# A change to a kernel

A Trainium2 kernel in Tile for eight cores. Each change is traced through the code before it is run; then its result is given, and at the end why.

## The inputs

From the reference program:

~~~python
kernel_name = 'mk_recurrent_d1_jaxref_r8_38261d'
~~~

The reference program's inputs, by name, type and shape, before any split over the cores:

~~~text
L0_attn_x: bfloat16 [16, 256, 128]
L0_attn_W_el: bfloat16 [128, 24]
L0_attn_b_el: bfloat16 [24]
L0_attn_W_le: bfloat16 [24, 128]
L0_attn_b_le: bfloat16 [128]
L0_ffn_router_w: bfloat16 [64, 128]
L0_ffn_e_bias: bfloat16 [64]
L0_ffn_Wg: bfloat16 [64, 128, 64]
L0_ffn_Wu: bfloat16 [64, 128, 64]
L0_ffn_Wd: bfloat16 [64, 64, 128]
L0_ffn_SWg: bfloat16 [128, 128]
L0_ffn_SWu: bfloat16 [128, 128]
L0_ffn_SWd: bfloat16 [128, 128]
~~~

## The kernel

This version passes the check below.

~~~python
import ml_dtypes
import numpy as np
import concourse.bass as bass
import concourse.tile as tile
from concourse import mybir
from concourse.libnrt import PhysicalAddress, get_dma_mask_from_physical, logical_to_physical_core_id
F32 = mybir.dt.float32
BF16 = mybir.dt.bfloat16
ACTF = mybir.ActivationFunctionType
ALU = mybir.AluOpType
AX = mybir.AxisListType
T = 512
NCH = 4
PARTS = [(0, 256), (256, 384), (384, 512)]
NH = len(PARTS)
NB = 4
EB = 64 // NB
Q = 128 // EB
JJ = 64 // Q
_A = np.array([[1, 1, 1, 0, 1, 1, 1, 0, 0, 0, 1, 1], [1, 1, 0, 1, 1, 1, 0, 0, 0, 1, 1, 0], [1, 0, 1, 1, 1, 0, 0, 0, 1, 1, 0, 1], [0, 1, 1, 1, 0, 0, 0, 1, 1, 0, 1, 1], [0, 0, 0, 0, 1, 1, 1, 1, 1, 1, 1, 1], [1, 1, 1, 1, 0, 0, 0, 0, 0, 0, 0, 0], [0, 0, 0, 0, 1, 1, 1, 1, 0, 0, 0, 0], [1, 1, 0, 0, 1, 1, 0, 0, 1, 1, 0, 0], [1, 0, 1, 0, 1, 0, 1, 0, 1, 0, 1, 0], [0, 1, 0, 1, 0, 1, 0, 1, 0, 1, 0, 1], [1, 0, 0, 1, 1, 0, 0, 1, 1, 0, 0, 1], [0, 1, 1, 0, 0, 1, 1, 0, 0, 1, 1, 0]], dtype=np.float32)
def input_shard_spec():
    return {"L0_attn_x": (("core_a", "core_b", "hbm"), None, None)}
def _constants():
    n = np.arange(128)
    rows = []
    weight = []
    kk = []
    for k in range(65):
        rows.append(np.cos(2 * np.pi * k * n / 128))
        weight.append(0.0 if k == 0 else 1.0 if k == 64 else 2.0)
        kk.append(k / 128)
    for k in range(1, 64):
        rows.append(np.sin(2 * np.pi * k * n / 128))
        weight.append(2.0)
        kk.append(k / 128)
    basis = np.stack(rows)
    scaled = -basis * (np.array(weight) / 128)[:, None]
    ka = np.array(kk) + 1e-8
    c1 = np.stack([1 + 0.5 * ka, -1 - 0.1 * ka**2], 1)
    c2 = np.stack([ka - np.pi, np.pi / 2 + ka], 1)
    sgn = np.tile(np.array([[0.2, -0.2]]), (128, 1))
    scs = np.array([2, 4, 8, 16, 32])
    lx = np.log(scs.astype(np.float64))
    den = 5 * np.sum(lx * lx) - np.sum(lx) ** 2
    ws = -(5 * lx - np.sum(lx)) / den
    k1 = np.arange(1024).reshape(128, 8) + 1
    dl = np.where(k1 > 1, np.log(k1) - np.log(np.maximum(k1 - 1, 1)), 0.0)
    wk = ws[None, :, None] * dl[:, None, :]
    parts = dict(
        kvals=k1,
        wk=wk.reshape(128, 40),
        c1=c1,
        c2=c2,
        sgn=sgn,
        basisT=basis.T,
        basis=basis,
        scaled=scaled,
    )
    off, o = {}, 0
    for k, v in parts.items():
        off[k] = (o, v.shape[1])
        o += v.shape[1]
    cm = np.concatenate(list(parts.values()), 1).astype(np.float32)
    ht = np.zeros((128, 12))
    ht[:24, :12] = np.concatenate([_A.T, np.eye(12)], axis=1).T
    rep = np.zeros((128, 64, Q))
    rep[np.arange(64), np.arange(64), :] = 1.0
    cb = np.concatenate([ht, rep.reshape(128, -1)], 1).astype(ml_dtypes.bfloat16)
    return cm, off, cb
class Kernel:
    def __init__(self, tc, ins, outs):
        self.tc, self.ins, self.out = tc, ins, outs[0]
        nc = self.nc = tc.nc
        self.spare = True
        self.V, self.S, self.G, self.PE = nc.vector, nc.scalar, nc.gpsimd, nc.tensor
    def run(self):
        tc = self.tc
        with (
            tc.tile_pool(name="const", bufs=1) as self.cp,
            tc.tile_pool(name="rot", bufs=6) as self.rp,
            tc.psum_pool(name="ps", bufs=1) as self.pp,
            tc.psum_pool(name="pgu", bufs=5) as self.pgu,
            tc.psum_pool(name="pa", bufs=1) as self.pa,
        ):
            every = self.every = self.cp.tile([128, 8, T], BF16, name="every")
            dall = self.dall = self.cp.tile([128, 8, 1], F32, name="dall")
            self.zz = self.cp.tile([128, 256], BF16, name="zz")
            self.V.memset(self.zz[:], 0.0)
            self.V.memset(every[:, 1:8, :], 0.0)
            self.acc = [self.pa.tile([128, 256], F32, name=f"acc{f}", tag=f"acc{f}") for f in range(2)]
            with tc.collective(replica_groups=[list(range(8))], shared_outs=[every[:], dall[:]], sems=NH + 1) as cc:
                self.cc = cc
                self.load()
                with tc.manual_schedule(engines={mybir.EngineType.PE, mybir.EngineType.DVE, mybir.EngineType.Activation, mybir.EngineType.Pool, mybir.EngineType.SP}):
                    self.norm()
                    self.experts()
    def sb(self, shape, dt, name):
        return self.cp.tile(shape, dt, name=name)
    def ps(self, shape, dt, name):
        return self.pp.tile(shape, dt, name=name, tag="ps")
    def gu(self, shape, dt, name):
        self.ngu = getattr(self, "ngu", -6) + 1
        if self.spare and self.ngu > 0 and self.ngu % 6 == 0:
            return self.ps(shape, dt, name)
        return self.pgu.tile(shape, dt, name=name, tag="gu")
    def K(self, name, p=128):
        o, w = self.co[name]
        return self.cst[:p, o : o + w]
    def load(self):
        nc, ins, G, S = self.nc, self.ins, self.G, self.S
        x = ins["L0_attn_x"]
        cm, self.co, cb = _constants()
        idn = nc.inline_tensor(np.eye(128).astype(ml_dtypes.bfloat16), "idn")
        cmain = nc.inline_tensor(cm, "cmain")
        cbf = nc.inline_tensor(cb, "cbf")
        sb = self.sb
        self.ident = sb([128, 128], BF16, "ident")
        self.x8 = sb([8, 128], BF16, "x8")
        self.rw = sb([64, 128], BF16, "rw")
        self.xr = sb([128, 2, 128], BF16, "xr")
        self.xs = sb([128, NCH, 128], BF16, "xs")
        self.cst = sb([128, cm.shape[1]], F32, "cst")
        self.bf = sb([128, cb.shape[1]], BF16, "bf")
        self.wel = sb([128, 24], F32, "wel")
        self.nbel = sb([128, 24], F32, "nbel")
        self.ebias = sb([128, 64], F32, "ebias")
        self.wle = sb([128, 128], BF16, "wle")
        self.wg = [sb([128, EB, 64], BF16, f"wg{b}") for b in range(NB)]
        self.wu = [sb([128, EB, 64], BF16, f"wu{b}") for b in range(NB)]
        self.wd = [sb([128, JJ, 128], BF16, f"wd{b}") for b in range(NB)]
        self.swg = sb([128, 128], BF16, "swg")
        self.swu = sb([128, 128], BF16, "swu")
        self.swd = sb([128, 128], BF16, "swd")
        def lw(q, b, k):
            es = slice(b * EB, (b + 1) * EB)
            if k == "d":
                q.dma_start(out=self.wd[b][:], in_=ins["L0_ffn_Wd"][es].rearrange("e (q j) h -> (e q) j h", q=Q))
            else:
                t, n = (self.wg, "L0_ffn_Wg") if k == "g" else (self.wu, "L0_ffn_Wu")
                q.dma_start(out=t[b][:], in_=ins[n][es].rearrange("e h i -> h e i"))
        q, a = nc.sync, nc.scalar
        xflat = x[:, :, :].rearrange("b s h -> (b s) h")
        q.dma_start(out=self.xs[:], in_=xflat.rearrange("(p c) h -> p c h", c=NCH))
        a.dma_start(out=self.ident[:], in_=idn[:, :])
        q.dma_start(out=self.rw[:], in_=ins["L0_ffn_router_w"][:, :])
        G.dma_start(out=self.x8[:], in_=x[0, 0:8, :])
        G.dma_start(out=self.ebias[:], in_=ins["L0_ffn_e_bias"][:].unsqueeze(0).to_broadcast([128, 64]))
        G.dma_start(out=self.wel[:], in_=ins["L0_attn_W_el"][:, :])
        G.dma_start(out=self.nbel[:], in_=ins["L0_attn_b_el"][:].unsqueeze(0).to_broadcast([128, 24]))
        q.dma_start(out=self.swg[:], in_=ins["L0_ffn_SWg"][:, :])
        q.dma_start(out=self.swu[:], in_=ins["L0_ffn_SWu"][:, :])
        lw(q, 0, "g")
        lw(q, 0, "u")
        q.dma_start(out=self.cst[:], in_=cmain[:, :])
        q.dma_start(out=self.bf[:], in_=cbf[:, :])
        q.dma_start(out=self.swd[:], in_=ins["L0_ffn_SWd"][:, :])
        lw(q, 0, "d")
        for k in "gud":
            lw(q, 1, k)
        for b in (2, 3):
            for k in "gud":
                lw(q, b, k)
    def chunk(self, t, c):
        if c < 2:
            return t[:, c * 128 : (c + 1) * 128]
        return t[:, 256:512].rearrange("h (f c p) -> h c f p", f=2, c=2)[:, c - 2]
    def warm(self, n=1):
        for _ in range(n):
            self.PE.matmul(self.acc[0][:, 0:256], lhsT=self.zz[:, 0:128], rhs=self.zz[:], start=True, stop=True)
    def split3(self, E, src, out, tmp):
        E.tensor_copy(out[0], src)
        E.tensor_tensor(tmp, src, out[0], ALU.subtract)
        E.tensor_copy(out[1], tmp)
        E.tensor_tensor(out[2], tmp, out[1], ALU.subtract)
    def norm(self):
        V, S, G, PE, sb, ps = self.V, self.S, self.G, self.PE, self.sb, self.gu
        xs, ident = self.xs, self.ident
        bits = self.bits = sb([128, NCH, 128], BF16, "bits")
        ones = sb([128, 128], BF16, "ones16")
        V.memset(ones[:], 1.0)
        self.onesf = sb([128, 128], F32, "onesf")
        G.memset(self.onesf[:], 1.0)
        st = sb([128, NCH, 6], F32, "st")
        mv = sb([128, NCH, 2], F32, "mv")
        rs = self.rs = sb([128, NCH], F32, "rs")
        st8 = sb([8, 6], F32, "st8")
        mv8 = sb([8, 2], F32, "mv8")
        rs8 = sb([8, 2], F32, "rs8")
        V.memset(rs8[:], -0.5)
        acc8 = sb([8, 5], F32, "acc8")
        cnt8 = sb([8, 5], F32, "cnt8")
        V.memset(acc8[:], 0.0)
        V.memset(cnt8[:], 0.0)
        ebh = self.ebh = sb([128, 64], F32, "ebh")
        G.tensor_scalar(ebh[:], self.ebias[:], 0.5, None, ALU.add)
        G.memset(bits[:], 0.0)
        G.memset(bits[:, :, 24:25], 1.0)
        G.memset(self.wle[:], 0.0)
        S.preload_act_table(ACTF.Sqrt)
        pxt = ps([128, NCH, 128], BF16, "pxt")
        xt = self.xt = sb([128, NCH, 128], BF16, "xt")
        self.warm(10)
        for c in range(NCH):
            PE.transpose(pxt[:, c, :], xs[:, c, :], ident[:])
        for c in range(NCH):
            V.bn_stats(st[:, c, :], xs[:, c, :])
        for c in range(NCH):
            V.bn_aggr(mv[:, c, :], st[:, c, :])
        prw = ps([128, 64], BF16, "prw")
        PE.transpose(prw[:], self.rw[:], ident[0:64, 0:64])
        rwt = sb([128, 64], BF16, "rwt")
        S.copy(xt[:], pxt[:])
        V.tensor_scalar(rs[:], mv[:, :, 1], 1e-5, None, ALU.add)
        S.activation(rs[:], rs[:], ACTF.Sqrt)
        S.copy(rwt[:], prw[:])
        S.preload_act_table(ACTF.Silu)
        V.bn_stats(st8[:], self.x8[:])
        V.bn_aggr(mv8[:], st8[:])
        G.tensor_scalar(mv8[:, 1:2], mv8[:, 1:2], 1e-5, None, ALU.add)
        G.tensor_tensor(rs8[:, 0:1], mv8[:, 1:2], rs8[:, 1:2], ALU.pow)
        self.warm(4)
        pws = ps([128, 64], F32, "pws")
        PE.matmul(pws[:], lhsT=ones[:], rhs=rwt[:], start=True, stop=True)
        nws = sb([128, 64], F32, "nws")
        plg = ps([128, NCH, 64], F32, "plg")
        for c in range(NCH):
            PE.matmul(plg[:, c, :], lhsT=xt[:, c, :], rhs=rwt[:], start=True, stop=True)
        self.warm()
        lg = sb([128, NCH, 64], F32, "lg")
        xn = sb([128, NCH, 128], BF16, "xn")
        pxb = ps([128, T], BF16, "pxb")
        rsh = sb([128, NCH], F32, "rsh")
        th = self.th = sb([128, NCH, 64], F32, "th")
        xb = self.xb = sb([128, T], BF16, "xb")
        xn8 = self.xn8 = sb([8, 128], F32, "xn8")
        def logit(c):
            V.scalar_tensor_tensor(lg[:, c, :], nws[:], mv[:, c, 0:1], plg[:, c, :], ALU.mult, ALU.add)
            S.activation(th[:, c, :], lg[:, c, :], ACTF.Tanh, scale=rsh[:, c : c + 1])
        V.reciprocal(rs[:], rs[:])
        for c in range(NCH):
            V.tensor_scalar(xn[:, c, :], xs[:, c, :], mv[:, c, 0:1], rs[:, c : c + 1], ALU.subtract, ALU.mult)
            PE.transpose(self.chunk(pxb, c), xn[:, c, :], ident[:])
            if c == 1:
                V.tensor_scalar(nws[:], pws[:], -1.0, None, ALU.mult)
                V.tensor_scalar(rsh[:], rs[:], 0.5, None, ALU.mult)
        self.warm(5)
        logit(0)
        V.tensor_copy(xb[:], pxb[:])
        for c in range(1, NCH):
            logit(c)
        V.tensor_scalar(xn8[:], self.x8[:], mv8[:, 0:1], rs8[:, 0:1], ALU.subtract, ALU.mult)
        sc = self.sc = sb([128, NCH, 64], F32, "sc")
        G.tensor_scalar(sc[:], th[:], 0.5, 0.5, ALU.mult, ALU.add)
        G.tensor_scalar(self.nbel[:], self.nbel[:], -1.0, None, ALU.mult)
        self.acc8, self.cnt8 = acc8, cnt8
        self.box = [(1, 4), (1, 16), (1, 64), (2, 128), (8, 128)]
        self.junk = [sb([8, 128], F32, f"junk{k}") for k in range(5)]
    def route(self, fill):
        V, S, G, PE, sb, ps = self.V, self.S, self.G, self.PE, self.sb, self.gu
        th = self.th
        sc = self.sc
        sfc = sb([128, NCH, 8, 8], F32, "sfc")
        V.scalar_tensor_tensor(sfc[:].rearrange("p c g k -> p c (g k)"), th[:], 0.5, self.ebh[:].unsqueeze(1).to_broadcast([128, NCH, 64]), ALU.mult, ALU.add)
        fill()
        a = sfc[:].rearrange("p c g k -> p (c g) k")
        NG = NCH * 8
        h1 = sb([128, NG, 4], F32, "h1")
        l1 = sb([128, NG, 4], F32, "l1")
        V.tensor_tensor(h1[:], a[:, :, 0:4], a[:, :, 4:8], ALU.max)
        V.tensor_tensor(l1[:], a[:, :, 0:4], a[:, :, 4:8], ALU.min)
        fill()
        h2 = sb([128, NG, 2], F32, "h2")
        m2 = sb([128, NG, 2], F32, "m2")
        l2 = sb([128, NG, 2], F32, "l2")
        V.tensor_tensor(h2[:], h1[:, :, 0:2], h1[:, :, 2:4], ALU.max)
        V.tensor_tensor(m2[:], h1[:, :, 0:2], h1[:, :, 2:4], ALU.min)
        V.tensor_tensor(l2[:], l1[:, :, 0:2], l1[:, :, 2:4], ALU.max)
        fill()
        V.tensor_tensor(l2[:], l2[:], m2[:], ALU.max)
        fill()
        h3 = sb([128, NG, 1], F32, "h3")
        m3 = sb([128, NG, 1], F32, "m3")
        l3 = sb([128, NG, 1], F32, "l3")
        V.tensor_tensor(h3[:], h2[:, :, 0:1], h2[:, :, 1:2], ALU.max)
        V.tensor_tensor(m3[:], h2[:, :, 0:1], h2[:, :, 1:2], ALU.min)
        V.tensor_tensor(l3[:], l2[:, :, 0:1], l2[:, :, 1:2], ALU.max)
        fill()
        V.tensor_tensor(l3[:], l3[:], m3[:], ALU.max)
        fill()
        gs = sb([128, NCH, 8], F32, "gs")
        V.tensor_tensor(gs[:].rearrange("p c (g o) -> p (c g) o", o=1), h3[:], l3[:], ALU.add)
        fill()
        g8 = sb([128, NCH, 8], F32, "g8")
        for c in range(NCH):
            V.max(g8[:, c, :], gs[:, c, :])
        fill()
        V.memset(g8[:, :, 4:8], 3e38)
        fill()
        gr = sb([128, NCH, 8], F32, "gr")
        for c in range(NCH):
            V.match_replace(gr[:, c, :], g8[:, c, :], gs[:, c, :], -1e30)
        fill()
        mk = sb([128, NCH, 64], F32, "mk")
        V.scalar_tensor_tensor(
            mk[:].rearrange("p c (g k) -> p (c g) k", k=8),
            gr[:].rearrange("p c (g o) -> p (c g) o", o=1).to_broadcast([128, NG, 8]),
            -1e30, a, ALU.is_equal, ALU.mult,
        )
        fill()
        e8 = sb([128, NCH, 8], F32, "e8")
        rp = sb([128, NCH, 64], F32, "rp")
        ws = sb([128, NCH, 64], F32, "ws")
        sm = sb([128, NCH], F32, "sm")
        cf = sb([128, NCH, 64], BF16, "cf")
        c64 = [sb([64, T // 2], BF16, f"c64{h}") for h in range(2)]
        ct01 = sb([128, 2, T // 2], BF16, "ct01")
        self.ct = [[ct01[:, b, :] if h == 0 and b < 2 else sb([128, T // 2], BF16, f"ct{h}{b}")[:] for b in range(NB)] for h in range(2)]
        for h in range(2):
            cs = slice(2 * h, 2 * h + 2)
            for c in (2 * h, 2 * h + 1):
                V.max(e8[:, c, :], mk[:, c, :])
            for c in (2 * h, 2 * h + 1):
                V.match_replace(rp[:, c, :], e8[:, c, :], mk[:, c, :], -1e30)
            for c in (2 * h, 2 * h + 1):
                V.scalar_tensor_tensor(ws[:, c, :], rp[:, c, :], -1e30, sc[:, c, :], ALU.is_equal, ALU.mult, accum_out=sm[:, c : c + 1])
            fill()
            V.tensor_scalar(sm[:, cs], sm[:, cs], 1e-20, 0.4, ALU.add, ALU.mult)
            fill()
            V.reciprocal(sm[:, cs], sm[:, cs])
            fill()
            V.tensor_tensor(cf[:, cs, :], ws[:, cs, :], sm[:, cs].unsqueeze(2).to_broadcast([128, 2, 64]), ALU.mult)
        yield
        for h in range(2):
            pct = ps([64, T // 2], BF16, "pct")
            for c in range(2):
                o = pct[:].rearrange("e (f c p) -> e c f p", f=2, c=2)[:, c] if h else pct[:, c * 128 : (c + 1) * 128]
                PE.transpose(o, cf[:, 2 * h + c, :], self.ident[:])
            S.copy(c64[h][:], pct[:])
            if h == 0:
                yield
                pcr = ps([128, 2, T // 2], F32, "pcr")
                for b in range(2):
                    PE.matmul(pcr[:, b, :], lhsT=self.bf[0:64, 12 + 128 * b : 140 + 128 * b], rhs=c64[h][:], start=True, stop=True)
                V.tensor_copy(ct01[:], pcr[:])
            for b in range(2 - 2 * h, NB):
                self.nc.sync.dma_start(out=self.ct[h][b], in_=c64[h][b * EB : (b + 1) * EB, :].unsqueeze(1).to_broadcast([EB, Q, T // 2]))
            if h:
                nc, ins = self.nc, self.ins
                nc.sync.dma_start(out=self.wle[0:24, :], in_=ins["L0_attn_W_le"][:, :])
                nc.sync.dma_start(out=self.wle[24:25, :], in_=ins["L0_attn_b_le"][:].unsqueeze(0))
                xv = self.ins["L0_attn_x"][:, :, :].rearrange("b s h -> (b s) h").rearrange("(f p c) h -> p f c h", f=2, c=NCH)
                for c in range(2):
                    self.nc.sync.dma_start(out=self.xr[c * 64 : c * 64 + 64], in_=xv[:, :, 2 + c, :])
            yield
    def prefix(self):
        V, PE, sb, ps = self.V, self.PE, self.sb, self.ps
        for s, (n, w) in enumerate(self.box):
            V.scalar_tensor_tensor(
                self.junk[s][0:n, 0:w], self.xn8[0:n, 0:w], 4.0 ** -(s + 1), self.onesf[0:n, 0:w], ALU.mult, ALU.mult,
                accum_out=self.acc8[0:n, s : s + 1],
            )
            yield
        pmean = self.acc[1][0:8, 0:5]
        PE.matmul(pmean, lhsT=self.onesf[0:8, 0:8], rhs=self.acc8[:], start=True, stop=True)
        yield
        yield
        yield
        yield
        yield
        mean8 = sb([8, 5], F32, "mean8")
        V.tensor_copy(mean8[:], pmean)
        yield
        for s, (n, w) in enumerate(self.box):
            V.scalar_tensor_tensor(
                self.junk[s][0:n, 0:w], self.xn8[0:n, 0:w], mean8[0:n, s : s + 1], self.onesf[0:n, 0:w], ALU.is_gt, ALU.mult,
                accum_out=self.cnt8[0:n, s : s + 1],
            )
            if s > 2:
                yield
    def steps(self):
        V, S, G, PE, sb, ps, K = self.V, self.S, self.G, self.PE, self.sb, self.ps, self.K
        xn8, ident, bf, cc = self.xn8, self.ident, self.bf, self.cc
        pBW = self.acc[1][:, 32:56]
        PE.matmul(pBW, lhsT=K("basisT"), rhs=self.wel[:], start=True, stop=True)
        BW = sb([128, 24], F32, "BW")
        S.copy(BW[:], pBW)
        yield 7
        pcnt = self.acc[1][:, 64:69]
        PE.matmul(pcnt, lhsT=self.onesf[0:8, :], rhs=self.cnt8[:], start=True, stop=True)
        yield 7.5
        cge = sb([128, 5, 8], F32, "cge")
        V.tensor_tensor(cge[:], pcnt.unsqueeze(2).to_broadcast([128, 5, 8]), K("kvals").unsqueeze(1).to_broadcast([128, 5, 8]), ALU.is_ge)
        yield 8
        dpart = sb([128, 1], F32, "dpart")
        junk2 = sb([128, 40], F32, "junk2")
        V.scalar_tensor_tensor(
            junk2[:], cge[:].rearrange("p s k -> p (s k)"), 1.0, K("wk"), ALU.mult, ALU.mult, accum_out=dpart[:],
        )
        yield 9.5
        pd = ps([128, 1], F32, "pd")
        PE.matmul(pd[:], lhsT=self.onesf[:], rhs=dpart[:], start=True, stop=True)
        yield 10
        Dm = sb([128, 1], F32, "Dm")
        V.tensor_scalar(Dm[:], pd[:], 1.0, 2.0, ALU.max, ALU.min)
        inc = cc.remote_dma_broadcast_einops(self.dall[:], Dm[:], remote_sem=cc.sems[NH], repeat="R p f -> S p R f")
        yield 13
        cc.wait_inc(cc.sems[NH], inc, acquire=[self.dall[:]])
        yield 13.5
        D = self.dall[:, 0, :]
        ar = sb([128, 2], F32, "ar")
        V.scalar_tensor_tensor(ar[:], K("sgn"), D, K("c1"), ALU.mult, ALU.add)
        V.scalar_tensor_tensor(ar[:], ar[:], D, K("c2"), ALU.mult, ALU.add)
        yield 14
        sn = sb([128, 2], F32, "sn")
        S.activation(sn[:], ar[:], ACTF.Sin)
        yield 15
        R = sb([128, 1], F32, "R")
        V.tensor_tensor(R[:], sn[:, 0:1], sn[:, 1:2], ALU.mult)
        br = sb([128, 128], F32, "br")
        V.tensor_scalar(br[:], K("scaled"), R[:], None, ALU.mult)
        yield 17
        pM = ps([128, 24], F32, "pM")
        PE.matmul(pM[:], lhsT=br[:], rhs=BW[:], start=True, stop=True)
        M3 = sb([128, 3, 24], BF16, "M3")
        mt = sb([128, 24], F32, "mt")
        V.tensor_copy(M3[:, 0, :], pM[:])
        V.tensor_tensor(mt[:], pM[:], M3[:, 0, :], ALU.subtract)
        V.tensor_copy(M3[:, 1, :], mt[:])
        V.tensor_tensor(M3[:, 2, :], mt[:], M3[:, 1, :], ALU.subtract)
        yield 18
        pC = ps([128, 128], F32, "pC")
        PE.matmul(pC[:], lhsT=br[:], rhs=K("basis"), start=True, stop=True)
        Cb = sb([128, 128], BF16, "Cb")
        S.copy(Cb[:], pC[:])
        yield 19
        plat = ps([128, NCH, 24], F32, "plat")
        for c in range(NCH):
            for k in range(3):
                PE.matmul(plat[:, c, :], lhsT=self.xt[:, c, :], rhs=M3[:, k, :], start=k == 0, stop=k == 2)
        yield 19
        bits = self.bits
        for c in range(NCH):
            V.scalar_tensor_tensor(bits[:, c, 0:24], plat[:, c, :], self.rs[:, c : c + 1], self.nbel[:], ALU.mult, ALU.is_gt)
        yield 21
        pb = ps([24, T], BF16, "pb")
        for c in range(NCH):
            PE.transpose(pb[:, c * 128 : (c + 1) * 128], bits[:, c, 0:24], ident[:])
        bt = sb([24, T], BF16, "bt")
        S.copy(bt[:], pb[:])
        yield 22.5
        psyn = ps([128, NCH, 12], F32, "psyn")
        for c in range(NCH):
            PE.matmul(psyn[:, c, :], lhsT=bt[:, c * 128 : (c + 1) * 128], rhs=bf[0:24, 0:12], start=True, stop=True)
        yield 22.5
        syn = sb([128, NCH, 12], F32, "syn")
        V.tensor_scalar(syn[:], psyn[:], 0.5, None, ALU.is_gt)
        wt = sb([128, NCH], F32, "wt")
        V.tensor_reduce(wt[:], syn[:], AX.X, ALU.add)
        fix = sb([128, NCH, 12], BF16, "fix")
        V.scalar_tensor_tensor(fix[:], wt[:].unsqueeze(2).to_broadcast([128, NCH, 12]), 3.5, syn[:], ALU.is_lt, ALU.mult)
        V.tensor_tensor(bits[:, :, 0:12], bits[:, :, 0:12], fix[:], ALU.not_equal)
        yield 24
        pb2 = ps([128, T], BF16, "pb2")
        for c in range(NCH):
            PE.transpose(self.chunk(pb2, c), bits[:, c, :], ident[:])
        bt2 = sb([128, T], BF16, "bt2")
        S.copy(bt2[:], pb2[:])
        yield 25.5
        pss = ps([128, T], F32, "pss")
        for f, (lo, hi) in enumerate(PARTS):
            for l, r, go in ((Cb, self.xb, True), (self.wle, bt2, False)):
                l, r = l[:], r[:, lo:hi]
                if f:
                    l, r = r, l
                PE.matmul(pss[:, lo:hi], lhsT=l, rhs=r, start=go, stop=not go)
        sT = self.sT = sb([128, T], BF16, "sT")
        S.copy(sT[:], pss[:])
        yield 100
    def experts(self):
        V, S, G, PE, sb, rp = self.V, self.S, self.G, self.PE, self.sb, self.rp
        acc = self.acc
        units = [("s", [0], 0, T)]
        for lo, hi in PARTS:
            k = 512 // (hi - lo)
            units += [(b, list(range(j, j + k)), lo, hi) for b in range(NB) for j in range(0, JJ, k)]
        n = len(units)
        nd = [0] * NH
        total = 1 + NB * JJ
        early = 8
        sT, uT, tT, hT = {}, {}, {}, {}
        def gate(i):
            b, js, lo, hi = units[i]
            w, m = hi - lo, len(js)
            g = self.gu([128, m * w], F32, "g")
            up = self.gu([128, m * w], F32, "u")
            for wt, sw, o in ((self.wg, self.swg, g), (self.wu, self.swu, up)):
                for k, j in enumerate(js):
                    lhs = sw[:] if b == "s" else wt[b][:].rearrange("h e (q j) -> h (e q) j", j=JJ)[:, :, j]
                    PE.matmul(o[:, k * w : (k + 1) * w], lhsT=lhs, rhs=self.xb[:, lo:hi], start=True, stop=True)
            s = rp.tile([128, m * w], BF16, name="s", tag="s", bufs=10)
            S.activation(s[:], g[:], ACTF.Silu)
            if i < 9 or i % 2 or i == n - 1:
                uc = rp.tile([128, m * w], BF16, name="uc", tag="uc", bufs=10)
                S.copy(uc[:], up[:])
                up = uc
            sT[i], uT[i] = s, up
        def prod(E, i):
            if i:
                t = rp.tile(list(sT[i].shape), BF16, name="t", tag="t", bufs=14)
            else:
                t = sb(list(sT[i].shape), BF16, "tsh")
            E.tensor_tensor(t[:], uT[i][:], sT[i][:], ALU.mult)
            tT[i] = t
        def coef(E, i):
            b, js, lo, hi = units[i]
            w, m = hi - lo, len(js)
            t = tT[i]
            if b == "s":
                hT[i] = t
                return
            h = rp.tile([128, m * w], BF16, name="h", tag="h", bufs=12)
            E.tensor_tensor(
                h[:].rearrange("p (k t) -> p k t", k=m), t[:].rearrange("p (k t) -> p k t", k=m),
                (self.ct[1][b][:, lo - 256 : hi - 256] if lo else self.ct[0][b]).unsqueeze(1).to_broadcast([128, m, w]), ALU.mult,
            )
            hT[i] = h
        def part(a, h, w):
            nd[a] += 1
            l, r = (w, h) if a == 0 else (h, w)
            PE.matmul(acc[a][:, 0 : PARTS[a][1] - PARTS[a][0]] if a == 0 else acc[a][:, 0:128], lhsT=l, rhs=r, start=nd[a] == 1, stop=nd[a] == total)
        def shared(a):
            part(a, hT[0][:, PARTS[a][0] : PARTS[a][1]], self.swd[:])
        def down(i):
            b, js, lo, hi = units[i]
            w = hi - lo
            if b == "s":
                shared(0)
                shared(1)
                return
            a = PARTS.index((lo, hi))
            if a == 2 and len(acc) == 2:
                acc.append(self.pa.tile([128, 256], F32, name="acc2", tag="acc0"))
                shared(2)
            for k, j in enumerate(js):
                part(a, hT[i][:, k * w : (k + 1) * w], self.wd[b][:, j, :])
        pre = self.prefix()
        route = self.route(lambda: next(pre, None))
        warm = self.warm
        for i in range(5):
            gate(i)
            prod(G, i)
            warm(2)
        next(route)
        for i in range(5, 7):
            gate(i)
            if i < 6:
                prod(G, i)
            warm(2)
        warm(2)
        steps = self.steps()
        at = next(steps)
        next(route)
        pool_h = [i for i in range(1, n - 2) if i % 8 in (0, 2, 3, 5, 6)]
        dve_h = [i for i in range(1, n) if i not in pool_h]
        ndown = 0
        def drain():
            nonlocal ndown
            down(ndown)
            ndown += 1
        def event(x):
            nonlocal at
            while at <= x:
                at = next(steps)
        coef(V, 0)
        done = False
        for i in range(7, n + 6):
            if i < n:
                gate(i)
            if i in (7, 8):
                next(route)
            if i == 8:
                self.spare = False
                warm()
                warm()
            if i == 7:
                prod(V, 6)
            if early <= i <= n:
                prod(V, i - 1)
            event(i)
            quota = 2
            while dve_h and dve_h[0] <= i - 2 and quota:
                coef(V, dve_h.pop(0))
                quota -= 1
            while pool_h and pool_h[0] <= i - 2:
                coef(G, pool_h.pop(0))
                if i < 20:
                    break
            event(i + 0.5)
            quota = 0 if i < 9 else 2 if i - ndown > 8 else 1
            while quota and ndown < n - 1 and ndown in hT:
                drain()
                quota -= 1
            if i == 26:
                fin = self.final(0, acc[0])
                next(fin)
            if i == 28:
                next(fin)
            if i == 32:
                self.gather(0)
            if ndown > 24 and i > 31 and not done:
                done = True
                self.last(1, acc[1])
        while ndown < n:
            drain()
        self.gather(1)
        self.last(2, acc[2])
        self.gather(2)
    def final(self, a, acc):
        V, S, PE, sb, ps, q = self.V, self.S, self.PE, self.sb, self.ps, self.nc.sync
        lo, hi = PARTS[a]
        nch = (hi - lo) // 128
        cs = slice(lo // 128, hi // 128)
        gT = sb([128, hi - lo], BF16, f"gT{a}")
        S.activation(gT[:], acc[:], ACTF.Silu)
        fT = sb([128, hi - lo], BF16, f"fT{a}")
        V.tensor_tensor(fT[:], gT[:], self.sT[:, lo:hi], ALU.mult)
        yield
        pf = ps([128, nch, 128], BF16, "pf")
        for c in range(nch):
            PE.transpose(pf[:, c, :], fT[:, c * 128 : (c + 1) * 128], self.ident[:])
        res = sb([128, nch, 128], BF16, f"res{a}")
        V.tensor_tensor(res[:], pf[:], self.xs[:, cs, :], ALU.add)
        resf = res[:].rearrange("p c h -> p (c h)")
        self.ov = self.out[:, :, :].rearrange("b s h -> (b s) h").rearrange("(r p c) h -> p r (c h)", r=8, p=128)
        q.dma_start(out=self.ov[:, 0, lo:hi], in_=resf)
        self.send(a, [(slice(0, 128), slice(lo, hi), resf)])
        yield
    def last(self, a, acc):
        S, sb = self.S, self.sb
        E = self.G if a == 1 else self.V
        lo, hi = PARTS[a]
        g = sb([128, 128], BF16, f"g{a}")
        S.activation(g[:], acc[:, 0:128], ACTF.Silu)
        f = sb([128, 128], BF16, f"f{a}")
        E.tensor_tensor(f[:], g[:], self.sT[:, lo:hi], ALU.mult)
        res = sb([128, 128], BF16, f"res{a}")
        E.tensor_tensor(res[:], f[:], self.xr[:, a - 1, :], ALU.add)
        rows = self.rows(a)
        pieces = [(rows, slice((2 + c) * 128, (3 + c) * 128), res[c * 64 : c * 64 + 64, :]) for c in range(2)]
        self.send(a, pieces)
        for r, cols, t in pieces:
            self.nc.sync.dma_start(out=self.ov[r, 0, cols], in_=t)
    def rows(self, a):
        return slice(64 * a - 64, 64 * a) if a else slice(0, 128)
    def cols(self, a):
        return slice(256, 512) if a else slice(0, 256)
    def send(self, a, pieces):
        tc, cc = self.tc, self.cc
        for arm in tc.SwitchCoreId([mybir.EngineType.Pool]):
            base = arm.logical - arm.logical % 8
            rank = arm.logical % 8
            dst = PhysicalAddress.from_phys(logical_to_physical_core_id(base, arm.node_id_4), node_id=arm.node_id_4)
            if rank == 0:
                if a == 0:
                    cc.wait_entry_barrier(synchronizes=[self.every[:, :, 0:256]])
                continue
            for rows, cols, t in pieces:
                cc.remote_dma(
                    self.every[rows, rank, cols], t, remote_sem=cc.sems[a],
                    pid=dst.pnc, routing_id=dst.rid,
                    dma_engine_mask=get_dma_mask_from_physical(arm.pa.phys, dst.phys),
                )
    def gather(self, a):
        tc, cc = self.tc, self.cc
        rows, cols = self.rows(a), self.cols(a)
        for arm in tc.SwitchCoreId([mybir.EngineType.Pool]):
            base = arm.logical - arm.logical % 8
            if arm.logical != base:
                continue
            dst = PhysicalAddress.from_phys(logical_to_physical_core_id(base, arm.node_id_4), node_id=arm.node_id_4)
            n = 0
            for r in range(1, 8):
                src = logical_to_physical_core_id(base + r, arm.node_id_4)
                n += bin(get_dma_mask_from_physical(src, dst.phys)).count("1")
            cc.wait_inc(cc.sems[a], n * (2 if a else 1), acquire=[self.every[rows, :, cols]])
        self.nc.sync.dma_start(out=self.ov[rows, 1:8, cols], in_=self.every[rows, 1:8, cols])
def kernel(tc, ins, outs):
    Kernel(tc, ins, outs).run()
~~~

## The check

Each version is built for the chip and then run in the instruction-level simulator with its race detector on. The run must end, and the outputs must be finite and agree with the reference within bounds. A version can fail by a data race, a semaphore race, a deadlock, NaN or inf, wrong values, a read of memory that it has not written, or a refusal by the build. The simulator fills memory that was never written with NaN and refuses most reads of bytes that still belong to an earlier tile. Tile gives a tile its slot at its first write; tiles of one tag take their slots in the order in which the code first writes them, while other ready work may be reordered; a deadlock over slots is found when the kernel is built. The race detector takes semaphore waits and drains, with what follows from them, as order. Queue order serves between TensorE's matmuls and transposes, except in the row-tile case below; on another engine it does not order a compute instruction's write after an earlier compute instruction's read, whatever the distance. It also counts as data races, when nothing orders them, two engines on one PSUM bank and 32-partition quadrant, reads included; two matmuls from different row tiles of one tiling mode into one bank and quadrant; and two Pool instructions in which different Q7 cores both read or both write the same 16 partitions, the cores being counted from each operand's start partition. A wait on an engine's compute instruction covers its earlier compute instructions. Most reads of SBUF or PSUM bytes last written under another tensor's name are refused, padding included.

## Change 1, to the kernel above

~~~diff
--- before.py
+++ after.py
@@ -1,3 +1,4 @@
+from contextlib import ExitStack
 import ml_dtypes
 import numpy as np
 import concourse.bass as bass
@@ -71,17 +72,16 @@
     def __init__(self, tc, ins, outs):
         self.tc, self.ins, self.out = tc, ins, outs[0]
         nc = self.nc = tc.nc
-        self.spare = True
         self.V, self.S, self.G, self.PE = nc.vector, nc.scalar, nc.gpsimd, nc.tensor
     def run(self):
         tc = self.tc
         with (
             tc.tile_pool(name="const", bufs=1) as self.cp,
             tc.tile_pool(name="rot", bufs=6) as self.rp,
-            tc.psum_pool(name="ps", bufs=1) as self.pp,
-            tc.psum_pool(name="pgu", bufs=5) as self.pgu,
             tc.psum_pool(name="pa", bufs=1) as self.pa,
+            ExitStack() as self.stack,
         ):
+            self.wide(True)
             every = self.every = self.cp.tile([128, 8, T], BF16, name="every")
             dall = self.dall = self.cp.tile([128, 8, 1], F32, name="dall")
             self.zz = self.cp.tile([128, 256], BF16, name="zz")
@@ -96,13 +96,25 @@
                     self.experts()
     def sb(self, shape, dt, name):
         return self.cp.tile(shape, dt, name=name)
+    def wide(self, on):
+        self.stack.close()
+        self.is_wide = on
+        pool = lambda name, bufs: self.stack.enter_context(self.tc.psum_pool(name=name, bufs=bufs))
+        if on:
+            self.pw = pool("pw", 3)
+        else:
+            self.pp, self.pgu = pool("ps", 1), pool("pgu", 5)
     def ps(self, shape, dt, name):
         return self.pp.tile(shape, dt, name=name, tag="ps")
     def gu(self, shape, dt, name):
-        self.ngu = getattr(self, "ngu", -6) + 1
-        if self.spare and self.ngu > 0 and self.ngu % 6 == 0:
-            return self.ps(shape, dt, name)
-        return self.pgu.tile(shape, dt, name=name, tag="gu")
+        if not self.is_wide:
+            return self.pgu.tile(shape, dt, name=name, tag="gu")
+        t = self.pw.tile([128, 1024], F32, name=name, tag="wide")
+        size = int(np.prod(shape[1:]))
+        t = t[0 : shape[0], 0 : size if dt == F32 else size // 2]
+        if dt != F32:
+            t = t.bitcast(dt)
+        return t.rearrange("p (c k) -> p c k", c=shape[1]) if len(shape) == 3 else t
     def K(self, name, p=128):
         o, w = self.co[name]
         return self.cst[:p, o : o + w]
@@ -206,23 +218,23 @@
             V.bn_stats(st[:, c, :], xs[:, c, :])
         for c in range(NCH):
             V.bn_aggr(mv[:, c, :], st[:, c, :])
-        prw = ps([128, 64], BF16, "prw")
-        PE.transpose(prw[:], self.rw[:], ident[0:64, 0:64])
+        prw = self.acc[1][:, 0:32].bitcast(BF16)
+        PE.transpose(prw, self.rw[:], ident[0:64, 0:64])
         rwt = sb([128, 64], BF16, "rwt")
         S.copy(xt[:], pxt[:])
         V.tensor_scalar(rs[:], mv[:, :, 1], 1e-5, None, ALU.add)
         S.activation(rs[:], rs[:], ACTF.Sqrt)
-        S.copy(rwt[:], prw[:])
+        S.copy(rwt[:], prw)
         S.preload_act_table(ACTF.Silu)
         V.bn_stats(st8[:], self.x8[:])
         V.bn_aggr(mv8[:], st8[:])
         G.tensor_scalar(mv8[:, 1:2], mv8[:, 1:2], 1e-5, None, ALU.add)
         G.tensor_tensor(rs8[:, 0:1], mv8[:, 1:2], rs8[:, 1:2], ALU.pow)
         self.warm(4)
-        pws = ps([128, 64], F32, "pws")
-        PE.matmul(pws[:], lhsT=ones[:], rhs=rwt[:], start=True, stop=True)
+        plg = ps([128, NCH + 1, 64], F32, "plg")
+        pws = plg[:, NCH, :]
+        PE.matmul(pws, lhsT=ones[:], rhs=rwt[:], start=True, stop=True)
         nws = sb([128, 64], F32, "nws")
-        plg = ps([128, NCH, 64], F32, "plg")
         for c in range(NCH):
             PE.matmul(plg[:, c, :], lhsT=xt[:, c, :], rhs=rwt[:], start=True, stop=True)
         self.warm()
@@ -241,7 +253,7 @@
             V.tensor_scalar(xn[:, c, :], xs[:, c, :], mv[:, c, 0:1], rs[:, c : c + 1], ALU.subtract, ALU.mult)
             PE.transpose(self.chunk(pxb, c), xn[:, c, :], ident[:])
             if c == 1:
-                V.tensor_scalar(nws[:], pws[:], -1.0, None, ALU.mult)
+                V.tensor_scalar(nws[:], pws, -1.0, None, ALU.mult)
                 V.tensor_scalar(rsh[:], rs[:], 0.5, None, ALU.mult)
         self.warm(5)
         logit(0)
@@ -486,29 +498,40 @@
         n = len(units)
         nd = [0] * NH
         total = 1 + NB * JJ
-        early = 8
         sT, uT, tT, hT = {}, {}, {}, {}
+        def fill(o, wt, sw, i):
+            b, js, lo, hi = units[i]
+            w = hi - lo
+            for k, j in enumerate(js):
+                lhs = sw[:] if b == "s" else wt[b][:].rearrange("h e (q j) -> h (e q) j", j=JJ)[:, :, j]
+                PE.matmul(o[:, k * w : (k + 1) * w], lhsT=lhs, rhs=self.xb[:, lo:hi], start=True, stop=True)
         def gate(i):
-            b, js, lo, hi = units[i]
-            w, m = hi - lo, len(js)
-            g = self.gu([128, m * w], F32, "g")
-            up = self.gu([128, m * w], F32, "u")
-            for wt, sw, o in ((self.wg, self.swg, g), (self.wu, self.swu, up)):
-                for k, j in enumerate(js):
-                    lhs = sw[:] if b == "s" else wt[b][:].rearrange("h e (q j) -> h (e q) j", j=JJ)[:, :, j]
-                    PE.matmul(o[:, k * w : (k + 1) * w], lhsT=lhs, rhs=self.xb[:, lo:hi], start=True, stop=True)
-            s = rp.tile([128, m * w], BF16, name="s", tag="s", bufs=10)
+            g = self.gu([128, 512], F32, "g")
+            up = self.gu([128, 512], F32, "u")
+            fill(g, self.wg, self.swg, i)
+            fill(up, self.wu, self.swu, i)
+            s = rp.tile([128, 512], BF16, name="s", tag="s", bufs=10)
             S.activation(s[:], g[:], ACTF.Silu)
-            if i < 9 or i % 2 or i == n - 1:
-                uc = rp.tile([128, m * w], BF16, name="uc", tag="uc", bufs=10)
+            if i % 2 or i == n - 1:
+                uc = rp.tile([128, 512], BF16, name="uc", tag="uc", bufs=10)
                 S.copy(uc[:], up[:])
                 up = uc
             sT[i], uT[i] = s, up
+        def pair(i, mid=lambda: None):
+            for d, wt, sw, f in ((sT, self.wg, self.swg, ACTF.Silu), (uT, self.wu, self.swu, ACTF.Copy)):
+                o = self.gu([128, 1024], F32, "gg")
+                t = sb([128, 1024], BF16, f"pair{i}{f.name}")
+                for k in range(2):
+                    fill(o[:, k * 512 : k * 512 + 512], wt, sw, i + k)
+                    d[i + k] = t[:, k * 512 : k * 512 + 512]
+                S.activation(t[:], o[:], f)
+                if d is sT:
+                    mid()
         def prod(E, i):
             if i:
-                t = rp.tile(list(sT[i].shape), BF16, name="t", tag="t", bufs=14)
+                t = rp.tile([128, 512], BF16, name="t", tag="t", bufs=14)
             else:
-                t = sb(list(sT[i].shape), BF16, "tsh")
+                t = sb([128, 512], BF16, "tsh")
             E.tensor_tensor(t[:], uT[i][:], sT[i][:], ALU.mult)
             tT[i] = t
         def coef(E, i):
@@ -546,20 +569,33 @@
         pre = self.prefix()
         route = self.route(lambda: next(pre, None))
         warm = self.warm
-        for i in range(5):
-            gate(i)
+        g = self.gu([128, 1024], F32, "g0")
+        s0, u0 = sb([128, 512], BF16, "s0"), sb([128, 512], BF16, "u0")
+        fill(g[:, 0:512], self.wg, self.swg, 0)
+        S.activation(s0[:], g[:, 0:512], ACTF.Silu)
+        fill(g[:, 512:1024], self.wu, self.swu, 0)
+        S.copy(u0[:], g[:, 512:1024])
+        sT[0], uT[0] = s0, u0
+        prod(G, 0)
+        warm(2)
+        for i in (1, 3):
+            pair(i)
             prod(G, i)
+            prod(G, i + 1)
+            warm(4)
+        next(route)
+        pair(5)
+        prod(G, 5)
+        warm(4)
+        steps = self.steps()
+        at = None
+        def middle():
+            nonlocal at
             warm(2)
-        next(route)
-        for i in range(5, 7):
-            gate(i)
-            if i < 6:
-                prod(G, i)
-            warm(2)
-        warm(2)
-        steps = self.steps()
-        at = next(steps)
-        next(route)
+            at = next(steps)
+            next(route)
+        pair(7, middle)
+        coef(V, 0)
         pool_h = [i for i in range(1, n - 2) if i % 8 in (0, 2, 3, 5, 6)]
         dve_h = [i for i in range(1, n) if i not in pool_h]
         ndown = 0
@@ -571,20 +607,19 @@
             nonlocal at
             while at <= x:
                 at = next(steps)
-        coef(V, 0)
+        next(route)
+        event(7)
+        prod(V, 6)
+        event(8)
+        next(route)
+        self.wide(False)
+        prod(V, 7)
+        warm(2)
         done = False
-        for i in range(7, n + 6):
+        for i in range(9, n + 6):
             if i < n:
                 gate(i)
-            if i in (7, 8):
-                next(route)
-            if i == 8:
-                self.spare = False
-                warm()
-                warm()
-            if i == 7:
-                prod(V, 6)
-            if early <= i <= n:
+            if i <= n:
                 prod(V, i - 1)
             event(i)
             quota = 2
@@ -596,7 +631,7 @@
                 if i < 20:
                     break
             event(i + 0.5)
-            quota = 0 if i < 9 else 2 if i - ndown > 8 else 1
+            quota = 2 if i - ndown > 8 else 1
             while quota and ndown < n - 1 and ndown in hT:
                 drain()
                 quota -= 1
~~~

### Trace

1. The hunks, in order.
 - `ExitStack` is imported and `self.spare` goes. PSUM pools `ps` and `pgu` leave the `with`; `self.stack` enters after `pa`, and `self.wide(True)` is called.
 - `wide(on)` closes the stack, then opens `pw` (3 slots) or `ps` (1) plus `pgu` (5). `gu` returns a view of a `[128, 1024]` F32 tile, tag `wide`, while `is_wide`.
 - `prw` moves into `acc[1][:, 0:32]` as bf16. `pws` becomes `plg[:, NCH, :]` of a `[128, 5, 64]` tile.
 - `fill` is split out of `gate`; `pair` does two units per `activation`; `prod` shapes become fixed.
 - The preamble covers units 0 to 8, calls `route` and `steps`, then `self.wide(False)`. The main loop starts at 9.
 - The drain quota loses its `i < 9` case.

2. PSUM space. `acc0` and `acc1` are 1 KiB each, padded to a bank: 2 banks. Wide phase: 3 × 1024 × 4 B = 3 × 2 banks = 6. Total 8 of 8. Narrow phase: 1 + 5 = 6, again 8. `acc2` reuses tag `acc0`. It fits exactly.

3. Pool lifetime. `wide(True)` closes an empty stack and opens `pw` after `pa`; `wide(False)` closes `pw` while it is the innermost PSUM pool, then opens `ps` and `pgu`; the `with` closes those first on exit. Last in, first out holds. An `ExitStack` accepts new entries after `close()`.
 Does anything call `self.ps` before `self.pp` exists? `prefix` and `steps` only bind the method early. In `steps`, `next` in `middle` gives 7. `event(7)` runs the `pcnt` step and leaves 7.5. `event(8)` runs `cge` and the `dpart` step and leaves 9.5. `pd = ps(...)` runs at `event(9.5)` in the trip i = 9, after `wide(False)`.

4. Does anything read a `pw` tile after the close? `route` has four yields: after the coefficients, after `pct` of h = 0, after `pcr`, after `pct` of h = 1. The four `next(route)` calls stand after `pair(3)`, in `middle`, after `event` is defined, and before `wide(False)`. All `gu` tiles of `route` are read by then. `sT` and `uT` for units 0 to 8 are SBUF (`s0`, `u0`, `pair...`). Nothing crosses; new tiles on those banks write before they are read, and their order after the old accessors is Tile's dependency work.

5. Views in `gu`. `pxt` [128, 4, 128] bf16: size 512, 256 F32 columns, bitcast to 512, split as 4 × 128. `pct` [64, 256] bf16: `t[0:64, 0:128]` bitcast to 256 columns. `pxb`: 256 F32 columns to 512, then `chunk` slices the same runs of 64. `pcr` F32 [128, 2, 256]: 2 KiB, one bank. `plg`: 320 × 4 = 1280 B, one bank. `g0` and `gg`: each `fill` half is 512 F32, one bank, and each matmul is 512 or 256 columns within it. Even, contiguous bf16 runs that start on a 4-byte boundary, as these do, keep transposes at their own addresses, as the Trainium skill's "PSUM — Partial Sum Buffer" requires.

6. `prw` in `acc[1]`. The transpose fills all 128 × 64 bf16 before `S.copy(rwt[:], prw)`. Later writers are `pmean`, `pBW` and `pcnt`, each `start=True, stop=True`. Could one of them clear bits of a running sum? `shared(1)` first accumulates at `down(0)` in trip 9; `pcnt` is read in `event(8)`, `pBW` before that, `mean8` inside the first `next(route)` (17 `fill` calls, 13 yields in `prefix`). No group is open when they write. The tensor is still `acc1`, so no foreign name is read.

7. `pws` in `plg`. Five independent matmuls share a bank; each is complete in one instruction, so cleared bits lose nothing. VectorE reads `pws` at c == 1 after all five; Tile orders the engines by bank within a tensor. `logit` has one PSUM tensor input, `plg`, since `nws` is SBUF.

8. Slot order of `wide`: pxt, plg, pxb, g0, pair1 ×2, pair3 ×2, pair5 ×2, pair7 Silu, pct0, pair7 Copy, pcr, pct1. The fourth tile needs one of the three slots free, for instance that of `pxt`: `S.copy(xt[:], pxt[:])` is traced in `norm`. g0's successors can take the slots of `plg` and `pxb`: `logit(3)` and `V.tensor_copy(xb[:], pxb[:])` also lie in `norm`. Every later tile's reader is traced before the next tile is taken, `middle` running after the Silu read. No wait points forward on any queue, so a slot cycle is ruled out.

9. `pair`. `S.activation(t[:], o[:], f)` reads 1024 F32 over two banks. Is that legal? The Trainium skill's "Advanced Engine Details and Errata" states that trn2 lets one instruction read several PSUM banks, and 1024 is below ScalarE's 4K limit. Output is a new `cp` tile per name: four pairs × two × 2 KiB = 16 KiB, plus 2 KiB for `s0` and `u0`; weights take about 24 KiB, rotating tiles 46 KiB, `every` 8 KiB, so SBUF is far from full.
 Units: n = 1 + 16 + 8 + 8 = 33, pairs cover 1 to 8, all of part 0 with m × w = 512. Correct index sets.

10. Engines of `prod`. GpSimd gets 0 to 5, whose inputs are SBUF. VectorE gets 6, 7, then 8 in trip 9 and i - 1 after. Even i from 10 leave `up` in PSUM, read by VectorE with an SBUF `s`. No unit is missed or doubled.

11. Loop schedule. Trip 9: `coef(V)` 1 and 4, `coef(G)` 2; quota 2 since 9 - 0 > 8, draining 0 and 1. Trip 10: V 7, G 3, drain 2. Trip 13: G 8, drain 5. Trip 16: `prod` 15 takes the 15th `t` tile, for 14 slots; t1 was read in trip 9. From trip 10 on, unit i - 8 drains; 6 was done in trip 12 and drains in 14. Live `h` tiles stay under 12. Old code also drained first at 9, so trips 26, 28 and 32 find the same `ndown`: `final(0)` follows unit 16's drain at 24. At trip 38 ndown is 31, and the tail loop ends it. In `pgu`, `up` of unit i is read before the trip that needs its slot, distance 5.

12. Weighing. Shapes, slots, bits, engines and the `steps` order all close. The riskiest new access is the first `ps`/`gu` write on banks of the closed `pw` pool; `self.stack.close()`, after the last `route` step has emitted its reads, closes it as far as the printed lines show. What remains is the builder's acceptance of `bitcast`, two-bank tiles and a pool swap inside the manual schedule. The forecast is a pass.

Verdict before the run: it passes the check (chance of passing: 77 in 100).

### Result

The version passed the check.

## Why change 1 passed

A near version deadlocked:

~~~text
concourse.bass_interp.DeadlockException: Deadlock detected!
Tile pair11_297 (needed by I-302, InstActivation from kernel.py::527) is waiting for a slot of tag 'pair11' (without tag= or offset=, a tile's tag is its name) of pool 'const' (bufs=1); all of that tag's slots are held by pair11_290.
Tile gg_413 (needed by I-415, InstMatmult from kernel.py::507) is waiting for a slot of tag 'wide' of pool 'pw' (bufs=3); all of that tag's slots are held by gg_296, gg_311, gg_318.
If the tiles on a line above must be live at the same time, raise bufs= for their tag or give some of them another tag.
[cut]
~~~

From that version to this one:

~~~diff
--- before.py
+++ after.py
@@ -521,5 +521,5 @@
             for d, wt, sw, f in ((sT, self.wg, self.swg, ACTF.Silu), (uT, self.wu, self.swu, ACTF.Copy)):
                 o = self.gu([128, 1024], F32, "gg")
-                t = sb([128, 1024], BF16, f"pair{i}{len(d)}")
+                t = sb([128, 1024], BF16, f"pair{i}{f.name}")
                 for k in range(2):
                     fill(o[:, k * 512 : k * 512 + 512], wt, sw, i + k)
~~~

The risky place is the tile that `pair` takes per pass. `sb` allocates from `const`, which has `bufs=1`, and a tile without `tag=` or `offset=` takes its name as tag. This rule comes from the message and from `self.cp.tile(shape, dt, name=name)`. The two passes must therefore differ in name. `f"pair{i}{f.name}"` makes them differ, `pair1Silu` and `pair1Copy`, and with `i` in 1, 3, 5, 7 all eight names are distinct.

The near version used `len(d)`. `sb` runs before `d[i + k]` is filled, and at `pair(1)` `sT` and `uT` each hold only unit 0, so both passes ask for `pair11`. `pair11_297`, needed by I-302, waits for `pair11_290`. That tile is read by `prod(G, 1)` and `prod(G, 2)`, which also read the Copy half that I-302 must write, so the wait never ends.

The `wide` line follows: `gg_296` (likely the Copy pass's PSUM tile) keeps its slot because its reader cannot run. `gg_311` and `gg_318` are likely those of `pair(3)`, whose two names would also match (`pair33`); the text there is cut.

With distinct names, each `wide` tile has a reader traced before the third later tile needs its slot, so three slots suffice. The old `gate` took rotating tiles tagged `s` and `uc`, without this collision.

The trace in hindsight. Step 9 decided it in passing, with "a new `cp` tile per name"; it did not test that the two names differ, and step 12 put the main risk on the pool swap instead. Step 8 argued the `wide` slots soundly but covered no `const` tag.

Two steps have false words. Step 10: "Even `i` from 10 leave `up` in PSUM"; unit 32 is copied, because `i == n - 1` with n = 33. Step 5: "`chunk` slices the same runs of 64"; chunks 0 and 1 are runs of 128.

The result settles step 12's doubts about `bitcast`, two-bank tiles and the pool swap, for build and simulator only. Running on the chip is not run.

To carry over. When a helper allocates several single-slot tiles under computed names, without `tag=` or `offset=`, evaluate each name at the moment of the call; two equal names share a tag, and if both tiles must be live together the build deadlocks.
